# A change to a kernel

A Trainium2 kernel in raw Bass for eight cores. Each change is traced through the code before it is run; then its result is given, and at the end why.

## The inputs

From the reference program:

~~~python
kernel_name = 'mk_recurrent_d1_jaxref_2048_cb9241'
def setup_inputs(seed: int = 0):
    np.random.seed(seed)
    _w = jnp.asarray
    def _L0_attn_setup():
        import jax, jax.numpy as jnp
        import numpy as np
        B, L, DM, H, N = (4, 4096, 2048, 32, 128)
        HD = DM // H
        key = jax.random.key(seed)
        ks = jax.random.split(key, 6)
        x = jax.random.normal(ks[0], (B, L, DM), dtype=jnp.float32)
        Wx = jax.random.normal(ks[1], (DM, 2 * N + H), dtype=jnp.float32) * 0.02
        Wg = jax.random.normal(ks[2], (DM, DM), dtype=jnp.float32) * 0.02
        bg = jnp.zeros((DM,), dtype=jnp.float32)
        Wo = jax.random.normal(ks[3], (DM, DM), dtype=jnp.float32) * 0.02
        A = -1.0 + 0.1 * jax.random.normal(ks[4], (H, N), dtype=jnp.float32)
        Dp = jnp.ones((H,), dtype=jnp.float32)
        return {'x': x, 'Wx': Wx, 'Wg': Wg, 'bg': bg, 'Wo': Wo, 'A': A, 'Dp': Dp}
    _L0_attn_in = _L0_attn_setup()
    def _L0_ffn_setup():
        import jax, jax.numpy as jnp
        import numpy as np
        DIM = 2048
        INNER = 8192
        EPS_RMS = 1e-06
        EPS_Q = 1e-05
        def simple_rms_norm(x, dim):
            rms = jnp.sqrt(jnp.mean(x * x, axis=-1, keepdims=True) + EPS_RMS)
            return x / rms * dim ** (-0.5)
        def activation_quant(x):
            scale = 127.0 / jnp.clip(jnp.max(jnp.abs(x), axis=-1, keepdims=True), EPS_Q)
            return jnp.clip(jnp.round(x * scale), -128, 127) / scale
        def weight_quant(w):
            return jnp.sign(w) * jnp.mean(jnp.abs(w))
        def bit_linear(x, w, b, dim_in):
            x_norm = simple_rms_norm(x, dim_in)
            x_q = activation_quant(x_norm)
            w_q = weight_quant(w)
            return jnp.einsum('bsd,od->bso', x_q, w_q) + b
        key = jax.random.key(seed)
        k1, k2, k3, k4, k5 = jax.random.split(key, 5)
        bound1 = 1.0 / np.sqrt(DIM)
        bound2 = 1.0 / np.sqrt(INNER)
        return {'x': jax.random.normal(k1, (4, 2048, DIM), dtype=jnp.float32), 'w1': jax.random.uniform(k2, (INNER, DIM), jnp.float32, -bound1, bound1), 'b1': jax.random.uniform(k3, (INNER,), jnp.float32, -bound1, bound1), 'w2': jax.random.uniform(k4, (DIM, INNER), jnp.float32, -bound2, bound2), 'b2': jax.random.uniform(k5, (DIM,), jnp.float32, -bound2, bound2)}
    _L0_ffn_in = _L0_ffn_setup()
    _d = {
        "L0_attn_x": _L0_attn_in["x"],
        "L0_attn_Wx": _L0_attn_in["Wx"],
        "L0_attn_Wg": _L0_attn_in["Wg"],
        "L0_attn_bg": _L0_attn_in["bg"],
        "L0_attn_Wo": _L0_attn_in["Wo"],
        "L0_attn_A": _L0_attn_in["A"],
        "L0_attn_Dp": _L0_attn_in["Dp"],
        "L0_ffn_w1": _L0_ffn_in["w1"],
        "L0_ffn_b1": _L0_ffn_in["b1"],
        "L0_ffn_w2": _L0_ffn_in["w2"],
        "L0_ffn_b2": _L0_ffn_in["b2"],
    }
    _x0 = _d["L0_attn_x"]
    _d["L0_attn_x"] = jax.random.normal(jax.random.fold_in(jax.random.key(seed), 1), (4, 2048, 2048), dtype=_x0.dtype)
    del _x0
    return _d
~~~

## The kernel

This version passes the check below. Parts that the changes do not touch are left out, as marked.

~~~python
import numpy as np
import ml_dtypes
from contextlib import ExitStack
import concourse.bass as bass
import concourse.mybir as mybir
from concourse.bass_utils import run_bass_kernel_spmd
F32 = mybir.dt.float32
BF16 = mybir.dt.bfloat16
I32 = mybir.dt.int32
AF = mybir.ActivationFunctionType
ALU = mybir.AluOpType
AX = mybir.AxisListType
B_, T, D = 4, 2048, 2048
H, N, HD = 32, 128, 64
INNER = 8192
TOWN = 1024
NCORES = 8
SQD = float(np.sqrt(D))
MAGIC = 12582912.0
def build_program():
    nc = bass.Bass("TRN2", target_bir_lowering=False)
    def dram(name, shape, dt, kind="ExternalInput"):
        return nc.dram_tensor(name, shape, dt, kind=kind).ap()
    x_hbm = dram("x_sh", [T, D], F32)
# ... lines 25 to 33 left out
    w2_hbm = dram("w2blk", [64, 128, 2048], F32)
# ... lines 35 to 39 left out
    out_hbm = dram("out", [TOWN, D], F32, "ExternalOutput")
    S1_hbm = dram("S1sc", [8, 16, 128, 512], F32, "Internal")
    S2_hbm = dram("S2sc", [24, 128, 512], F32, "Internal")
    s_hbm = dram("ssc", [32, 128, 512], F32, "Internal")
    al2_hbm = dram("al2sc", [1, 128], F32, "Internal")
    EARLY = [[], [(0, 0), (0, 1)], [(0, 2)], [(0, 3), (1, 0)], [(0, 4), (1, 1), (1, 2)],
             [(0, 5), (1, 3), (1, 4)], [(0, 6), (1, 5), (1, 6)], [(0, 7), (1, 7)]]
    GROUPS = [g for tile in EARLY for g in tile] + [(ib, t) for ib in range(2, 16) for t in range(8)]
    BLOCK_END = [max(n for n, g in enumerate(GROUPS) if g[0] == ib) + 1 for ib in range(16)]
    def early_groups(L):
        first = sum(len(g) for g in EARLY[:L])
        return range(first, first + len(EARLY[L]))
    def other_tile(n):
        return 8 + (n - 16) // 2 if 16 <= n < 32 and n % 2 == 0 else None
    def proj_step(n):
        return n - 33 if 33 <= n < 37 else None
    def unit_of(n):
        return n - 38 if 38 <= n < 38 + 64 else None
    def gate_of(n):
        return n - 107 if 107 <= n < 123 else None
    with ExitStack() as ctx:
        base = nc.sbuf_base
        base = (base + 31) // 32 * 32
        def sb(name, at, cols, dt):
            return nc.alloc_sbuf_tensor_at(name, [128, cols], dt, offset=base + at)
        KB = 1024
# ... lines 66 to 73 left out
        a1col = sb("a1col", 1664, 24, F32)
        alphas = sb("alphas", 1760, 96, F32)
        aw1 = sb("aw1", 2176, 128, F32)
# ... lines 77 to 110 left out
        k2T = ([sb(f"k2T{i}", (6 + 16 * i) * KB, INNER, BF16) for i in range(4)]
               + [sb("k2T4", 158 * KB, INNER, BF16), sb("k2T5", 174 * KB, INNER, BF16),
                  sb("k2T6", 142 * KB, INNER, BF16), sb("k2T7", 190 * KB, INNER, BF16)])
        w2f = [sb(f"w2f{i}", (70 + 8 * i) * KB, 2048, F32) for i in range(3)]
        sg2 = [sb(f"sg2_{i}", (94 + 4 * i) * KB, 2048, BF16) for i in range(6)]
        b2B = sb("b2B_t", 118 * KB, D, F32)
        al2B = sb("al2B", 3584, 128, F32)
        zb = [sb(f"zb{i}", (126 + 2 * i) * KB, 512, F32) for i in range(8)]
        sin = [sb(f"sin{i}", (70 + 2 * i) * KB, 512, F32) for i in range(6)]
        xin = [sb(f"xin{i}", (82 + 2 * i) * KB, 512, F32) for i in range(6)]
        pm = ctx.enter_context(nc.psum_tensor("pm", [128, 4096], F32))
        pmb = pm.bitcast(BF16)
        def S(name):
            return ctx.enter_context(nc.semaphore(name))
# ... lines 125 to 148 left out
        q1_done, q2_done, tp_done, tev_done = S("q1_done"), S("q2_done"), S("tp_done"), S("tev_done")
        wo_in = [S(f"wo_in{i}") for i in range(2)]
        wo_done, sev_done = S("wo_done"), S("sev_done")
        s_out = [S(f"s_out{i}") for i in range(3)]
        w2_in = [S(f"w2_in{i}") for i in range(3)]
        sgn2, abs2, f2_done = S("sgn2"), S("abs2"), S("f2_done")
        ev2_dve, ev2_act = S("ev2_dve"), S("ev2_act")
        S2_out = [S(f"S2_out{i}") for i in range(8)]
        al2_v, al2_out, al2_in = S("al2_dve"), S("al2_out"), S("al2_in")
        b2_in = S("b2_in")
        z_in = [S(f"z_in{i}") for i in range(8)]
        s_in = [S(f"s_in{i}") for i in range(6)]
        xf_in = [S(f"xf_in{i}") for i in range(6)]
        fz_done, si_done, ms_done, ax_done = S("fz_done"), S("si_done"), S("ms_done"), S("ax_done")
        o_out = [S(f"o_out{i}") for i in range(8)]
        block = ctx.enter_context(nc.Block())
        def bank(b):
            return pm[:, b * 512:(b + 1) * 512]
        def bank_bf(b):
            return pmb[:, b * 1024:(b + 1) * 1024]
        def wo_of(t):
            return range((0, 10, 18, 25, 32)[min(t, 4)], (10, 18, 25, 32, 32)[min(t, 4)])
        def by_chunks(dst, i, half):
            return dst.rearrange("p (k t) -> p k t", k=16)[:, 8 * half:8 * half + 8, i * 128:(i + 1) * 128]
        def src_bank(b):
            return bank_bf(b).rearrange("p (k t) -> p k t", k=8)
        @block.sync
        def _(e):
            for q in range(64):
                if q >= 3:
                    e.wait_ge(sgn1, q - 2)
                    e.wait_ge(abs1, q - 2)
                e.dma_start(out=w1f[q % 3][:], in_=w1_hbm[q]).then_inc(w1_in[q % 3], 16)
            e.wait_ge(pg_done, 16)
            e.wait_ge(sf_done, 16)
            e.dma_start(out=b1B[:], in_=b1B_hbm).then_inc(b1_in, 16)
            e.wait_ge(sgn1, 64)
            e.wait_ge(abs1, 64)
            for t in range(8):
                for c in range(4):
                    if t == 0:
                        if c == 2:
                            e.wait_ge(f1_done, 128)
                        for i in range(4):
                            e.wait_ge(s1_out[i], 16 * (2 * (4 * c + 3) + 1))
                    if t >= 1:
                        e.wait_ge(q2_done, 8 * (t - 1) + 2 * c + 2)
                    if t == 1 and c == 0:
                        for i in range(4):
                            e.wait_ge(s1_out[i], 16 * 32)
                    e.dma_start(out=row[:, c * 2048:(c + 1) * 2048].rearrange("p (b i) -> p b i", b=4),
                                in_=S1_hbm[t, 4 * c:4 * c + 4].rearrange("b p i -> p b i")).then_inc(row_in[c], 16)
            e.wait_ge(z_done, 32)
            for q in range(64):
                if q >= 3:
                    e.wait_ge(sgn2, q - 2)
                    e.wait_ge(abs2, q - 2)
                e.dma_start(out=w2f[q % 3][:], in_=w2_hbm[q]).then_inc(w2_in[q % 3], 16)
                if q == 8:
                    e.wait_ge(q2_done, 64)
                    e.dma_start(out=b2B[:], in_=b2B_hbm).then_inc(b2_in, 16)
            e.wait_ge(al2_v, 1)
            e.dma_start(out=al2_hbm.rearrange("o p -> p o"), in_=alphas[:, 81:82]).then_inc(al2_out, 16)
            e.wait_ge(al2_out, 16)
            e.dma_start(out=al2B[:], in_=al2_hbm.broadcast_to([128, 128])).then_inc(al2_in, 16)
            e.wait_ge(sgn2, 64)
            e.wait_ge(abs2, 64)
            for i in range(3):
                e.wait_ge(s_out[i], 16 * (11, 11, 10)[i])
            for i in range(8):
                e.wait_ge(S2_out[i], 16 * 3)
            for v in range(32):
                db, t = v // 8, v % 8
                b, b6 = v % 8, v % 6
                if db < 3:
                    if v >= 8:
                        e.wait_ge(o_out[b], 16 * (v // 8))
                    e.dma_start(out=zb[b][:], in_=S2_hbm[v]).then_inc(z_in[b], 16)
                if v >= 6:
                    e.wait_ge(ms_done, v - 5)
                e.dma_start(out=sin[b6][:], in_=s_hbm[v]).then_inc(s_in[b6], 16)
                if v >= 6:
                    e.wait_ge(ax_done, v - 5)
                e.dma_start(out=xin[b6][:], in_=x_hbm[TOWN + t * 128:TOWN + (t + 1) * 128, db * 512:(db + 1) * 512]
                            ).then_inc(xf_in[b6], 16)
            for b in range(8):
                e.wait_ge(o_out[b], 16 * 4)
        @block.scalar
        def _(e):
            for dst, src in ((eyeb, eyeb_hbm), (At, At_hbm), (Dpc, Dpc_hbm), (bgc, bgc_hbm), (onehot, onehot_hbm)):
                e.dma_start(out=dst[:], in_=src).then_inc(const_in, 16)
            e.dma_start(out=maskc[:64], in_=maskc_hbm).then_inc(const_in, 16)
            def sign1(q):
                ib = q // 4
                if q % 4 == 0 and ib >= 2:
                    e.wait_ge(f1_done, BLOCK_END[ib - 2])
                e.wait_ge(w1_in[q % 3], 16 * (q // 3 + 1))
                e.activation(out=sl[ib % 2][:, (q % 4) * 2048:(q % 4 + 1) * 2048], in_=w1f[q % 3][:],
                             func=AF.Sign).then_inc(sgn1, 1)
            def store1(n):
                ib, t = GROUPS[n]
                e.wait_ge((ev1_dve, ev1_act)[n % 2], n // 2 + 1)
                e.dma_start(out=S1_hbm[t, ib], in_=ev1[n % 4][:]).then_inc(s1_out[n % 4], 16)
            def evict1(n):
                if n % 2:
                    e.wait_ge(f1_done, n + 1)
                    if n >= 4:
                        e.wait_ge(s1_out[n % 4], 16 * (n // 4))
                    e.activation(out=ev1[n % 4][:], in_=bank(n % 4), func=AF.Copy).then_inc(ev1_act, 1)
                    store1(n - 1)
                    store1(n)
            def own_sums(L):
                o = 24 * (L % 2)
                e.wait_ge(x_in[L % 2], 16 * (L // 2 + 1))
                if L >= 2:
                    e.wait_ge(tr_done, 2 * (L - 1))
                    e.wait_ge(nb_done, L - 1)
                e.activation(out=xnb[L % 2][:], in_=xt[L % 2][:], func=AF.Identity,
                             accum_out=ls[:, o:o + 1]).then_inc(ln_a, 1)
                e.wait_ge(ln_a, 2 * L + 1)
                e.activation(out=xnb[L % 2][:], in_=xt[L % 2][:], func=AF.Square,
                             accum_out=ls[:, o + 1:o + 2]).then_inc(ln_a, 1)
            def normed(L):
                o = 24 * (L % 2)
                e.wait_ge(nb_done, L + 1)
                if L >= 8:
                    e.wait_ge(tr_done, 2 * (L - 1))
                else:
                    e.wait_ge(ln_a, 2 * L + 2)
                e.activation(out=xnb[L % 2][:], in_=xt[L % 2][:], func=AF.Identity, scale=ls[:, o + 10:o + 11],
                             bias=ls[:, o + 12:o + 13]).then_inc(xn_done, 1)
            def evict_xn(L):
                e.wait_ge(tr_done, 2 * L + 1)
                e.activation(out=by_chunks(xnT_ow if L < 8 else xnT_ot, L % 8, 0), in_=src_bank(4),
                             func=AF.Copy).then_inc(evx_a, 1)
            own_sums(0)
            for L in range(8):
# ... lines 286 to 316 left out
            def unit(r):
                h, d, a = r // 2, d_t[r % 6], a_t[r % 3]
                e.wait_ge(dm_done, r + 1)
                e.activation(out=d[:], in_=d[:], func=AF.Ln, bias=1.0).then_inc(ln_done, 1)
                e.wait_ge(ln_done, r + 1)
                if r >= 3:
                    e.wait_ge(sc_done, r - 2)
                e.activation(out=a[:], in_=d[:], func=AF.Exp, scale=At[:, h:h + 1]).then_inc(ex_done, 1)
                e.wait_ge(ex_done, r + 1)
                e.activation(out=d[:], in_=d[:], func=AF.Square).then_inc(dd_done, 1)
            for n in range(16, 128):
# ... lines 328 to 340 left out
                if c is not None:
                    e.wait_ge(pg_done, c + 1)
                    if c >= 1:
                        e.wait_ge(yf_done, c)
                    e.activation(out=gt[:], in_=pm[:, 3072:4096], func=AF.Sigmoid, bias=bgc[:, c:c + 1]).then_inc(gt_done, 1)
                if n % 2 == 0 and n // 8 < 15:
                    sign1(4 * (n // 8 + 1) + (n % 8) // 2)
                evict1(n)
            def wo_evict(u):
                e.wait_ge(wo_done, u + 1)
                if u >= 3:
                    e.wait_ge(s_out[u % 3], 16 * (u // 3))
                e.activation(out=sev[u % 3][:], in_=bank(u % 4), func=AF.Copy).then_inc(sev_done, 1)
                e.wait_ge(sev_done, u + 1)
                e.dma_start(out=s_hbm[u], in_=sev[u % 3][:]).then_inc(s_out[u % 3], 16)
            for t in range(8):
                us = list(wo_of(t))
                for c in range(4):
                    n = 4 * t + c
                    rc = row[:, c * 2048:(c + 1) * 2048]
                    e.wait_ge(z_done, n + 1)
                    e.activation(out=rc, in_=rc, func=AF.Gelu).then_inc(ge_done, 1)
                for c in range(4):
                    n = 4 * t + c
# ... lines 365 to 380 left out
                if t == 7:
                    for q in range(2):
                        e.wait_ge(w2_in[q], 16)
                        e.activation(out=sg2[q][:], in_=w2f[q][:], func=AF.Sign).then_inc(sgn2, 1)
                for p in range(8):
                    n = 8 * t + p
                    e.wait_ge(tp_done, n + 1)
                    e.activation(out=k2T[t][:, p * 1024:(p + 1) * 1024], in_=bank_bf(4 + n % 2), func=AF.Copy).then_inc(tev_done, 1)
            for db in range(4):
                for q in range(16 * db + 5, min(64, 16 * db + 21)) if db else range(2, 21):
                    e.wait_ge(w2_in[q % 3], 16 * (q // 3 + 1))
                    if q < 6:
                        e.wait_ge(q2_done, 64)
                    else:
                        e.wait_ge(f2_done, 8 * (q - 5))
                    e.activation(out=sg2[q % 6][:], in_=w2f[q % 3][:], func=AF.Sign).then_inc(sgn2, 1)
                if db < 3:
                    for t in range(1, 8, 2):
                        v = 8 * db + t
                        e.wait_ge(f2_done, 8 * (16 * db + 15) + t + 1)
                        if v >= 8:
                            e.wait_ge(S2_out[v % 8], 16 * (v // 8))
                        else:
                            for i in range(2):
                                e.wait_ge(s_out[i], 16 * 11)
                        e.activation(out=zb[v % 8][:], in_=bank(t), func=AF.Copy).then_inc(ev2_act, 1)
            def store_out(v):
                e.wait_ge(ax_done, v + 1)
                e.dma_start(out=out_hbm[(v % 8) * 128:(v % 8 + 1) * 128, (v // 8) * 512:(v // 8 + 1) * 512],
                            in_=zb[v % 8][:]).then_inc(o_out[v % 8], 16)
            for v in range(32):
                e.wait_ge(fz_done, v + 1)
                e.activation(out=zb[v % 8][:], in_=zb[v % 8][:], func=AF.Silu).then_inc(si_done, 1)
                if v >= 3:
                    store_out(v - 3)
            for v in range(29, 32):
                store_out(v)
        @block.vector
        def _(e):
            ns = 0
            e.memset(onesf[:], 1.0).then_inc(ones_set, 1)
            def abs_sum1(q):
                e.wait_ge(w1_in[q % 3], 16 * (q // 3 + 1))
                e.reduce_sum(out=aw1[:, q:q + 1], in_=w1f[q % 3][:], axis=AX.X, apply_absolute_value=True).then_inc(abs1, 1)
            def evict1(n):
                if n % 2 == 0:
                    e.wait_ge(f1_done, n + 1)
                    if n >= 4:
                        e.wait_ge(s1_out[n % 4], 16 * (n // 4))
                    e.tensor_copy(ev1[n % 4][:], bank(n % 4)).then_inc(ev1_dve, 1)
            def evict_xn(L):
                e.wait_ge(tr_done, 2 * L + 2)
                e.tensor_copy(by_chunks(xnT_ow if L < 8 else xnT_ot, L % 8, 1), src_bank(5)).then_inc(evx_d, 1)
            def extremes(L):
                o = 24 * (L % 2)
                e.wait_ge(x_in[L % 2], 16 * (L // 2 + 1))
                e.reduce_max(out=ls[:, o + 2:o + 3], in_=xt[L % 2][:], axis=AX.X).then_inc(mm_done, 1)
                e.tensor_reduce(out=ls[:, o + 3:o + 4], in_=xt[L % 2][:], axis=AX.X, op=ALU.min).then_inc(mm_done, 1)
            extremes(0)
            for L in range(8):
                o = 24 * (L % 2)
                def c_(i, w=1):
                    return ls[:, o + i:o + i + w]
# ... lines 444 to 463 left out
                e.scalar_tensor_tensor(out=c_(14), in0=c_(2), scalar=c_(4), in1=c_(13), op0=ALU.subtract,
                                       op1=ALU.max).then_inc(st, 1)
                e.wait_ge(pw_done, L + 1)
                e.scalar_tensor_tensor(out=c_(12), in0=c_(4), scalar=-1.0, in1=c_(10), op0=ALU.mult,
# ... lines 468 to 518 left out
            def other_bias(L):
                o = 24 * (L % 2)
                e.wait_ge(pw_done, L + 1)
                e.scalar_tensor_tensor(out=ls[:, o + 12:o + 13], in0=ls[:, o + 4:o + 5], scalar=-1.0,
                                       in1=ls[:, o + 10:o + 11], op0=ALU.mult, op1=ALU.mult).then_inc(nb_done, 1)
            def project(p):
                idx = (2, 3, 0, 1)[p]
                c0 = idx * 512
                e.wait_ge(e_set, p + 1)
                e.tensor_copy(ehl[:64, c0:c0 + 512], etmp[:64]).then_inc(hi_set, 1)
                e.wait_ge(hi_set, p + 1)
                e.tensor_sub(ehl[32:64, c0:c0 + 512], etmp[32:64], ehl[32:64, c0:c0 + 512]).then_inc(lo_set, 1)
                if idx >= 2:
                    e.wait_ge(pC_done, p + 1)
                    e.tensor_copy(Cfm[:, p * 512:(p + 1) * 512], bank(6)).then_inc(C_set, 1)
            def product(r):
                if r == 0:
                    e.wait_ge(eB_set, 4)
                    e.wait_ge(pE_done, 4)
                if r >= 6:
                    if r % 2:
                        e.wait_ge(py_done, (r - 5) // 2)
                    else:
                        e.wait_ge(sc_done, r - 4)
                half = r % 2
                e.wait_ge(pu_done, r + 1)
                e.tensor_mul(d_t[r % 6][:], eB[:, half * TOWN:(half + 1) * TOWN], pm[:, 2048:3072]).then_inc(dm_done, 1)
            def scan(r):
                d = d_t[r % 6]
                e.wait_ge(ex_done, r + 1)
                e.wait_ge(dd_done, r + 1)
                if r % 2:
                    e.wait_ge(sc_done, r)
                e.tensor_tensor_scan(out=d[:], data0=a_t[r % 3][:], data1=d[:],
                                     initial=d_t[(r - 1) % 6][:, TOWN - 1:TOWN] if r % 2 else 0.0,
                                     op0=ALU.mult, op1=ALU.add).then_inc(sc_done, 1)
            for n in range(16, 128):
# ... lines 556 to 576 left out
                if c is not None:
# ... lines 578 to 583 left out
                    e.wait_ge(gt_done, c + 1)
                    e.tensor_mul(yfB[:, c * TOWN:(c + 1) * TOWN], sf[:], gt[:]).then_inc(yf_done, 1)
                if n % 2 == 0 and n // 8 < 15:
                    abs_sum1(4 * (n // 8 + 1) + (n % 8) // 2)
                evict1(n)
                if n == 120:
                    e.wait_ge(abs1, 64)
                    e.reduce_sum(out=alphas[:, 82:83], in_=aw1[:, 0:64], axis=AX.X).then_inc(al_v, 1)
            e.wait_ge(al_p, 1)
            e.tensor_scalar(out=a1col[:, 0:8], in0=qsm[:, 64:72], scalar1=bank(4)[:, 0:1],
# ... lines 594 to 596 left out
            for t in range(8):
# ... lines 598 to 602 left out
                for c in range(4):
                    e.wait_ge(ge_done, 4 * t + c + 1)
                    e.reduce_max(out=hs[:, 4 + c:5 + c], in_=row[:, c * 2048:(c + 1) * 2048], axis=AX.X,
                                 apply_absolute_value=True).then_inc(mx_done, 1)
                e.wait_ge(mx_done, 4 * t + 4)
                e.reduce_max(out=hs[:, 8:9], in_=hs[:, 4:8], axis=AX.X).then_inc(hst, 1)
                e.wait_ge(sq2_done, 4 * t + 4)
                e.reduce_sum(out=hs[:, 9:10], in_=hs[:, 0:4], axis=AX.X).then_inc(hst, 1)
                e.wait_ge(hst, 6 * t + 2)
                e.tensor_scalar(out=hs[:, 11:12], in0=hs[:, 9:10], scalar1=1.0, scalar2=1e-6 * INNER,
                                op0=ALU.mult, op1=ALU.add).then_inc(hst, 1)
                e.wait_ge(pw2_done, t + 1)
                e.tensor_scalar(out=a1col[:, 8 + t:9 + t], in0=hs[:, 8:9], scalar1=hs[:, 10:11], scalar2=1e-5,
                                op0=ALU.mult, op1=ALU.max).then_inc(hst, 1)
                e.wait_ge(hst, 6 * t + 4)
                e.reciprocal(out=hs[:, 12:13], in_=a1col[:, 8 + t:9 + t]).then_inc(hst, 1)
                e.wait_ge(hst, 6 * t + 5)
                e.tensor_scalar(out=hs[:, 13:14], in0=hs[:, 12:13], scalar1=127.0, scalar2=hs[:, 10:11],
# ... lines 621 to 630 left out
                            e.wait_ge(tp_done, n - 1)
                        e.tensor_scalar(out=k2c[p][:], in0=row[:, (2 * c + p) * 1024:(2 * c + p + 1) * 1024],
                                        scalar1=MAGIC, scalar2=None, op0=ALU.subtract).then_inc(q2_done, 1)
            for db in range(4):
                for q in range(16 * db + 5, min(64, 16 * db + 21)) if db else range(0, 21):
                    e.wait_ge(w2_in[q % 3], 16 * (q // 3 + 1))
                    e.reduce_sum(out=aw1[:, 64 + q:65 + q], in_=w2f[q % 3][:], axis=AX.X,
                                 apply_absolute_value=True).then_inc(abs2, 1)
                if db < 3:
                    for t in range(0, 8, 2):
                        v = 8 * db + t
                        e.wait_ge(f2_done, 8 * (16 * db + 15) + t + 1)
                        if v >= 8:
                            e.wait_ge(S2_out[v % 8], 16 * (v // 8))
                        else:
                            for i in range(2):
                                e.wait_ge(s_out[i], 16 * 11)
                        e.tensor_copy(zb[v % 8][:], bank(t)).then_inc(ev2_dve, 1)
            e.wait_ge(abs2, 64)
            e.reduce_sum(out=alphas[:, 81:82], in_=aw1[:, 64:128], axis=AX.X).then_inc(al2_v, 1)
            e.wait_ge(al2_in, 16)
            e.reduce_sum(out=alphas[:, 83:84], in_=al2B[:], axis=AX.X).then_inc(al2_v, 1)
            e.wait_ge(al2_v, 2)
            e.tensor_scalar(out=a1col[:, 16:24], in0=a1col[:, 8:16], scalar1=alphas[:, 83:84],
                            scalar2=1.0 / (127.0 * INNER * D), op0=ALU.mult, op1=ALU.mult).then_inc(al2_v, 1)
            e.wait_ge(al2_v, 3)
            e.wait_ge(b2_in, 16)
            def times_s(v):
                e.wait_ge(si_done, v + 1)
                e.wait_ge(s_in[v % 6], 16 * (v // 6 + 1))
                e.tensor_mul(zb[v % 8][:], zb[v % 8][:], sin[v % 6][:]).then_inc(ms_done, 1)
            for v in range(32):
                db, t = v // 8, v % 8
                if db < 3:
                    e.wait_ge(z_in[v % 8], 16 * (v // 8 + 1))
                    src = zb[v % 8][:]
                else:
                    e.wait_ge(f2_done, 8 * 63 + t + 1)
                    e.wait_ge(o_out[v % 8], 16 * (v // 8))
                    src = bank(t)
                e.scalar_tensor_tensor(out=zb[v % 8][:], in0=src, scalar=a1col[:, 16 + t:17 + t],
                                       in1=b2B[:, db * 512:(db + 1) * 512], op0=ALU.mult, op1=ALU.add).then_inc(fz_done, 1)
                if v >= 1:
                    times_s(v - 1)
            times_s(31)
        @block.tensor
        def _(e):
            def group1(n):
                ib, t = GROUPS[n]
                if n >= 4:
                    e.wait_ge((ev1_dve, ev1_act)[n % 2], n // 2 - 1)
                if ib < 2:
                    e.wait_ge(evk, 2 * (t + 1))
                for k in range(16):
                    if k % 4 == 0 and (n < 16 or t == 0):
                        e.wait_ge(sgn1, 4 * ib + k // 4 + 1)
                    m = e.matmul(bank(n % 4), k1T[:, k * TOWN + t * 128:k * TOWN + (t + 1) * 128],
                                 sl[ib % 2][:, k * 512:(k + 1) * 512], start=(k == 0), stop=(k == 15))
                m.then_inc(f1_done, 1)
            def turn(L):
                e.wait_ge(xn_done, L + 1)
                for half in range(2):
                    if L >= 1:
                        e.wait_ge((evx_a, evx_d)[half], L)
                    for k in range(8 * half, 8 * half + 8):
                        m = e.transpose(bank_bf(4 + half)[:, (k % 8) * 128:(k % 8 + 1) * 128],
                                        xnb[L % 2][:, k * 128:(k + 1) * 128], eyeb[:])
                    m.then_inc(tr_done, 1)
# ... lines 699 to 734 left out
            def spread(r):
                h, half = r // 2, r % 2
                if r == 0:
                    e.wait_ge(lo_set, 4)
                    e.wait_ge(sel_in, 32)
                else:
                    e.wait_ge(dm_done, r)
                for tc in range(2):
                    m = e.matmul(bank(4 + tc), bsel[:64, h * 128:(h + 1) * 128],
                                 ehl[:64, half * TOWN + tc * 512:half * TOWN + (tc + 1) * 512], start=True, stop=True)
                m.then_inc(pu_done, 1)
            def y_sum(h):
                if h == 0:
                    e.wait_ge(eB_set, 4)
                    e.wait_ge(e_set, 4)
                e.wait_ge(yp_done, h + 1)
                for tc in range(2):
                    m = e.matmul(bank(6 + tc)[:64], onehot[:, 31 - h:95 - h],
                                 d_t[(2 * h + 1) % 6][:, tc * 512:(tc + 1) * 512], start=(h == 0), stop=(h == H - 1))
                m.then_inc(py_done, 1)
# ... lines 755 to 773 left out
            for n in range(16, 128):
# ... lines 775 to 786 left out
                if n == 125:
                    e.wait_ge(sf_done, 16)
                    e.wait_ge(al_v, 1)
                    e.wait_ge(ones_set, 1)
                    e.matmul(bank(4)[:, 0:1], onesf[:], alphas[:, 82:83], start=True, stop=True).then_inc(al_p, 1)
            def wo_group(u):
                db, t = u // 8, u % 8
# ... lines 794 to 798 left out
                if t == 0:
                    e.wait_ge(wo_in[db % 2], 16 * (db // 2 + 1))
                if u >= 4:
                    e.wait_ge(sev_done, u - 3)
                for k in range(16):
                    m = e.matmul(bank(u % 4), yfB[:, k * TOWN + t * 128:k * TOWN + (t + 1) * 128],
                                 WoB[db % 2][:, k * 512:(k + 1) * 512], start=(k == 0), stop=(k == 15))
                m.then_inc(wo_done, 1)
            for t in range(8):
                for u in wo_of(t):
                    wo_group(u)
                for p in range(8):
                    n = 8 * t + p
                    e.wait_ge(q2_done, n + 1)
                    if n >= 2:
                        e.wait_ge(tev_done, n - 1)
                    if n == 0:
                        e.wait_ge(al_v, 2)
                    for k in range(8):
                        m = e.transpose(bank_bf(4 + n % 2)[:, k * 128:(k + 1) * 128], k2c[p % 2][:, k * 128:(k + 1) * 128], eyeb[:])
                    m.then_inc(tp_done, 1)
            for q in range(64):
                db, g = q // 16, q % 16
                e.wait_ge(sgn2, q + 1)
                for t in range(8):
                    if q == 0:
                        e.wait_ge(tev_done, 64)
                        e.wait_ge(sev_done, 32)
                    elif g == 0:
                        e.wait_ge((ev2_dve, ev2_act)[t % 2], 4 * (db - 1) + t // 2 + 1)
                    for c in range(4):
                        ic = 4 * g + c
                        m = e.matmul(bank(t), k2T[t][:, ic * 128:(ic + 1) * 128], sg2[q % 6][:, c * 512:(c + 1) * 512],
                                     start=(ic == 0), stop=(ic == 63))
                    m.then_inc(f2_done, 1)
        @block.gpsimd
        def _(e):
            def x_load(L):
                r0 = TOWN + L * 128 if L < 8 else (L - 8) * 128
                e.dma_start(out=xt[L % 2][:], in_=x_hbm[r0:r0 + 128, :]).then_inc(x_in[L % 2], 16)
            x_load(0)
            x_load(1)
# ... lines 841 to 864 left out
            def wg_load(c):
                e.dma_start(out=WgB[c % 3][:], in_=Wg_hbm[c]).then_inc(wg_in[c % 3], 16)
# ... lines 867 to 875 left out
            wg_load(2)
            def wo_load(db):
                if db >= 2:
                    e.wait_ge(wo_done, 8 * (db - 1))
                e.dma_start(out=WoB[db % 2].rearrange("p (k c) -> p k c", k=16),
                            in_=Wo_hbm[:, db * 512:(db + 1) * 512].rearrange("(k p) c -> p k c", p=128)
                            ).then_inc(wo_in[db % 2], 16)
            for c in range(3, 16):
                e.wait_ge(pg_done, c - 2)
# ... lines 885 to 899 left out
            for db in range(3):
                for t in range(8):
                    v = 8 * db + t
                    e.wait_ge((ev2_dve, ev2_act)[t % 2], 4 * db + t // 2 + 1)
                    e.dma_start(out=S2_hbm[v], in_=zb[v % 8][:]).then_inc(S2_out[v % 8], 16)
            for v in range(32):
                e.wait_ge(ms_done, v + 1)
                e.wait_ge(xf_in[v % 6], 16 * (v // 6 + 1))
                e.tensor_add(zb[v % 8][:], zb[v % 8][:], xin[v % 6][:]).then_inc(ax_done, 1)
    return nc
def host_inputs(full):
    x = np.asarray(full["L0_attn_x"], np.float32)
    Wx = np.asarray(full["L0_attn_Wx"], np.float32)
    WxP = np.concatenate([Wx[:, :N], Wx[:, 2 * N:], Wx[:, 2 * N:], Wx[:, N:2 * N]], axis=1)
    WxP = np.ascontiguousarray(WxP.reshape(16, 128, 320).transpose(1, 0, 2)).reshape(128, 16 * 320)
    Wg = np.asarray(full["L0_attn_Wg"], np.float32)
    Wgb = np.ascontiguousarray(Wg.reshape(16, 128, 16, 128).transpose(2, 1, 0, 3)).reshape(16, 128, 2048)
    bg = np.asarray(full["L0_attn_bg"], np.float32)
    Wo = np.ascontiguousarray(np.asarray(full["L0_attn_Wo"], np.float32))
    A = np.asarray(full["L0_attn_A"], np.float32)
    Dp = np.asarray(full["L0_attn_Dp"], np.float32)
    w1 = np.asarray(full["L0_ffn_w1"], np.float32)
    b1 = np.asarray(full["L0_ffn_b1"], np.float32)
    w2 = np.asarray(full["L0_ffn_w2"], np.float32)
    b2 = np.asarray(full["L0_ffn_b2"], np.float32)
    At = np.ascontiguousarray(A.T)
    Dpc = np.ascontiguousarray(np.repeat(Dp, HD).reshape(16, 128).T)
    bgc = np.ascontiguousarray(bg.reshape(16, 128).T)
    w1blk = np.ascontiguousarray(w1.reshape(16, 512, 4, 4, 128).transpose(0, 2, 4, 3, 1)).reshape(64, 128, 2048)
    w2blk = np.ascontiguousarray(w2.reshape(4, 512, 16, 4, 128).transpose(0, 2, 4, 3, 1)).reshape(64, 128, 2048)
    b1B = np.ascontiguousarray(np.broadcast_to(b1, (128, INNER)))
    b2B = np.ascontiguousarray(np.broadcast_to(b2, (128, D)))
    onehot = np.zeros((128, 95), np.float32)
    onehot[:, 31] = 1
    onehot[:, 63] = 1
    selst = np.zeros((64, 16, 128), ml_dtypes.bfloat16)
    for c in range(16):
        for p in range(128):
            h = (c * 128 + p) // HD
            selst[h, c, p] = 1
            selst[32 + h, c, p] = 1
    bsel = np.zeros((64, H, 128), ml_dtypes.bfloat16)
    for h in range(H):
        bsel[h, h, :] = 1
        bsel[32 + h, h, :] = 1
    eyeb = np.eye(128).astype(ml_dtypes.bfloat16)
    shared = dict(Wx=WxP, Wg=Wgb, bgc=bgc, Wo=Wo, At=At, Dpc=Dpc, w1blk=w1blk, b1B=b1B, w2blk=w2blk, b2B=b2B,
                  onehot=onehot, selst=selst.reshape(64, 16 * 128), bsel=bsel.reshape(64, H * 128), eyeb=eyeb)
    in_maps = []
    for c in range(NCORES):
        b, gg = c // 2, c % 2
        if gg == 1:
            xs = np.ascontiguousarray(x[b])
        else:
            xs = np.ascontiguousarray(
                np.concatenate([np.zeros((TOWN, D), np.float32), x[b, :TOWN]], axis=0))
        m = dict(shared)
        m["x_sh"] = xs
        m["maskc"] = np.full((64, 1), 0.0 if gg == 1 else -40.0, np.float32)
        in_maps.append(m)
    return in_maps
def assemble(results):
    out = np.empty((B_, T, D), np.float32)
    for c in range(NCORES):
        b, gg = c // 2, c % 2
        out[b, gg * TOWN:(gg + 1) * TOWN, :] = results[c]["out"]
    return out
def kernel(**inputs):
    in_maps = host_inputs(inputs)
    nc = build_program()
    res = run_bass_kernel_spmd(nc, in_maps, core_ids=list(range(NCORES)))
    return assemble(res.results)
~~~

## The check

Each version is built for the chip and then run in the instruction-level simulator with its race detector on. The run must end, and the outputs must be finite and agree with the reference within bounds. A version can fail by a data race, a semaphore race, a deadlock, NaN or inf, wrong values, a read of memory that it has not written, or a refusal by the build. The simulator fills memory that was never written with NaN and refuses most reads of bytes that still belong to an earlier tile.

## Change 1, to the kernel above

~~~diff
--- before.py
+++ after.py
@@ -57,6 +57,19 @@
         return n - 38 if 38 <= n < 38 + 64 else None
     def gate_of(n):
         return n - 107 if 107 <= n < 123 else None
+    ORDER2 = []
+    for q in range(64):
+        ORDER2.append((q, True, q < 48))
+        if 16 <= q < 48 and q % 2:
+            ORDER2.append((48 + (q - 16) // 2, False, True))
+    SIGNS2 = [sum(s for _, s, _ in ORDER2[:i + 1]) for i in range(len(ORDER2))]
+    SUMS2 = [sum(a for _, _, a in ORDER2[:i + 1]) for i in range(len(ORDER2))]
+    PLACE2 = {q: i for i, (q, sign, _) in enumerate(ORDER2) if sign}
+    LAST_SUM = max(i for i in range(len(ORDER2)) if ORDER2[i][2])
+    def sums_upto(q):
+        return [i for i in range(PLACE2[q] + 1) if ORDER2[i][2]]
+    def f2_tile_end(db, t):
+        return 8 * (16 * db + 15) + t + 1 if db < 3 else 8 * 60 + 4 * (t + 1)
     with ExitStack() as ctx:
         base = nc.sbuf_base
         base = (base + 31) // 32 * 32
@@ -115,9 +128,12 @@
         sg2 = [sb(f"sg2_{i}", (94 + 4 * i) * KB, 2048, BF16) for i in range(6)]
         b2B = sb("b2B_t", 118 * KB, D, F32)
         al2B = sb("al2B", 3584, 128, F32)
-        zb = [sb(f"zb{i}", (126 + 2 * i) * KB, 512, F32) for i in range(8)]
-        sin = [sb(f"sin{i}", (70 + 2 * i) * KB, 512, F32) for i in range(6)]
-        xin = [sb(f"xin{i}", (82 + 2 * i) * KB, 512, F32) for i in range(6)]
+        zb8 = [sb(f"zb{i}", (126 + 2 * i) * KB, 512, F32) for i in range(8)]
+        zb = zb8[:4]
+        sin = [sb(f"sin{i}", (134 + 2 * i) * KB, 512, F32) for i in range(2)]
+        xin = [sb(f"xin{i}", (138 + 2 * i) * KB, 512, F32) for i in range(2)]
+        sin8 = [sb(f"sin8_{i}", (70 + 2 * i) * KB, 512, F32) for i in range(8)]
+        xin8 = [sb(f"xin8_{i}", (86 + 2 * i) * KB, 512, F32) for i in range(4)]
         pm = ctx.enter_context(nc.psum_tensor("pm", [128, 4096], F32))
         pmb = pm.bitcast(BF16)
         def S(name):
@@ -156,16 +172,25 @@
         S2_out = [S(f"S2_out{i}") for i in range(8)]
         al2_v, al2_out, al2_in = S("al2_dve"), S("al2_out"), S("al2_in")
         b2_in = S("b2_in")
-        z_in = [S(f"z_in{i}") for i in range(8)]
-        s_in = [S(f"s_in{i}") for i in range(6)]
-        xf_in = [S(f"xf_in{i}") for i in range(6)]
+        z_in = [S(f"z_in{i}") for i in range(4)]
+        s_in = [S(f"s_in{i}") for i in range(2)]
+        xf_in = [S(f"xf_in{i}") for i in range(2)]
+        s8_in, x8_in = [S(f"s8_in{i}") for i in range(8)], [S(f"x8_in{i}") for i in range(8)]
         fz_done, si_done, ms_done, ax_done = S("fz_done"), S("si_done"), S("ms_done"), S("ax_done")
-        o_out = [S(f"o_out{i}") for i in range(8)]
+        o_out = [S(f"o_out{i}") for i in range(4)]
         block = ctx.enter_context(nc.Block())
         def bank(b):
             return pm[:, b * 512:(b + 1) * 512]
         def bank_bf(b):
             return pmb[:, b * 1024:(b + 1) * 1024]
+        def s_place(v):
+            return sin[v % 2] if v < 24 else sin8[v - 24]
+        def x_place(v):
+            return xin[v % 2] if v < 24 else xin8[v - 24] if v < 28 else (sin + xin)[v - 28]
+        def s_ready(v):
+            return (s_in[v % 2], 16 * (v // 2 + 1)) if v < 24 else (s8_in[v - 24], 16)
+        def x_ready(v):
+            return (xf_in[v % 2], 16 * (v // 2 + 1)) if v < 24 else (x8_in[v - 24], 16)
         def wo_of(t):
             return range((0, 10, 18, 25, 32)[min(t, 4)], (10, 18, 25, 32, 32)[min(t, 4)])
         def by_chunks(dst, i, half):
@@ -199,40 +224,50 @@
                     e.dma_start(out=row[:, c * 2048:(c + 1) * 2048].rearrange("p (b i) -> p b i", b=4),
                                 in_=S1_hbm[t, 4 * c:4 * c + 4].rearrange("b p i -> p b i")).then_inc(row_in[c], 16)
             e.wait_ge(z_done, 32)
-            for q in range(64):
-                if q >= 3:
-                    e.wait_ge(sgn2, q - 2)
-                    e.wait_ge(abs2, q - 2)
-                e.dma_start(out=w2f[q % 3][:], in_=w2_hbm[q]).then_inc(w2_in[q % 3], 16)
-                if q == 8:
+            def final_loads(v):
+                db, t = v // 8, v % 8
+                if v == 0:
+                    for i in range(8):
+                        e.wait_ge(S2_out[i], 16 * 3)
+                if db < 3:
+                    if v >= 4:
+                        e.wait_ge(o_out[v % 4], 16 * (v // 4))
+                    e.dma_start(out=zb[v % 4][:], in_=S2_hbm[v]).then_inc(z_in[v % 4], 16)
+                    if v >= 2:
+                        e.wait_ge(ms_done, v - 1)
+                elif v == 24:
+                    e.wait_ge(sgn2, 64)
+                e.dma_start(out=s_place(v)[:], in_=s_hbm[v]).then_inc(s_ready(v)[0], 16)
+                if 2 <= v < 24:
+                    e.wait_ge(ax_done, v - 1)
+                if v == 28:
+                    e.wait_ge(ax_done, 24)
+                e.dma_start(out=x_place(v)[:],
+                            in_=x_hbm[TOWN + t * 128:TOWN + (t + 1) * 128, db * 512:(db + 1) * 512]
+                            ).then_inc(x_ready(v)[0], 16)
+            vs = list(range(24))
+            for i, (q, sign, summed) in enumerate(ORDER2):
+                if i >= 3:
+                    e.wait_ge(sgn2, SIGNS2[i - 3])
+                    e.wait_ge(abs2, SUMS2[i - 3])
+                e.dma_start(out=w2f[i % 3][:], in_=w2_hbm[q]).then_inc(w2_in[i % 3], 16)
+                if i == 8:
                     e.wait_ge(q2_done, 64)
+                    for j in range(3):
+                        e.wait_ge(s_out[j], 16 * (11, 11, 10)[j])
                     e.dma_start(out=b2B[:], in_=b2B_hbm).then_inc(b2_in, 16)
-            e.wait_ge(al2_v, 1)
-            e.dma_start(out=al2_hbm.rearrange("o p -> p o"), in_=alphas[:, 81:82]).then_inc(al2_out, 16)
-            e.wait_ge(al2_out, 16)
-            e.dma_start(out=al2B[:], in_=al2_hbm.broadcast_to([128, 128])).then_inc(al2_in, 16)
-            e.wait_ge(sgn2, 64)
-            e.wait_ge(abs2, 64)
-            for i in range(3):
-                e.wait_ge(s_out[i], 16 * (11, 11, 10)[i])
-            for i in range(8):
-                e.wait_ge(S2_out[i], 16 * 3)
-            for v in range(32):
-                db, t = v // 8, v % 8
-                b, b6 = v % 8, v % 6
-                if db < 3:
-                    if v >= 8:
-                        e.wait_ge(o_out[b], 16 * (v // 8))
-                    e.dma_start(out=zb[b][:], in_=S2_hbm[v]).then_inc(z_in[b], 16)
-                if v >= 6:
-                    e.wait_ge(ms_done, v - 5)
-                e.dma_start(out=sin[b6][:], in_=s_hbm[v]).then_inc(s_in[b6], 16)
-                if v >= 6:
-                    e.wait_ge(ax_done, v - 5)
-                e.dma_start(out=xin[b6][:], in_=x_hbm[TOWN + t * 128:TOWN + (t + 1) * 128, db * 512:(db + 1) * 512]
-                            ).then_inc(xf_in[b6], 16)
-            for b in range(8):
-                e.wait_ge(o_out[b], 16 * 4)
+                if i == LAST_SUM + 2:
+                    e.wait_ge(al2_v, 1)
+                    e.dma_start(out=al2_hbm.rearrange("o p -> p o"), in_=alphas[:, 81:82]).then_inc(al2_out, 16)
+                    e.wait_ge(al2_out, 16)
+                    e.dma_start(out=al2B[:], in_=al2_hbm.broadcast_to([128, 128])).then_inc(al2_in, 16)
+                if q >= 53:
+                    for v in vs[2 * (q - 53):2 * (q - 53) + 2]:
+                        final_loads(v)
+            for v in range(22, 32):
+                final_loads(v)
+            for b in range(4):
+                e.wait_ge(o_out[b], 16 * 8)
         @block.scalar
         def _(e):
             for dst, src in ((eyeb, eyeb_hbm), (At, At_hbm), (Dpc, Dpc_hbm), (bgc, bgc_hbm), (onehot, onehot_hbm)):
@@ -386,34 +421,41 @@
                     n = 8 * t + p
                     e.wait_ge(tp_done, n + 1)
                     e.activation(out=k2T[t][:, p * 1024:(p + 1) * 1024], in_=bank_bf(4 + n % 2), func=AF.Copy).then_inc(tev_done, 1)
+            def store_out(v):
+                e.wait_ge(ax_done, v + 1)
+                e.dma_start(out=out_hbm[(v % 8) * 128:(v % 8 + 1) * 128, (v // 8) * 512:(v // 8 + 1) * 512],
+                            in_=zb[v % 4][:]).then_inc(o_out[v % 4], 16)
+            def silu(v):
+                e.wait_ge(fz_done, v + 1)
+                e.activation(out=zb[v % 4][:], in_=zb[v % 4][:], func=AF.Silu).then_inc(si_done, 1)
             for db in range(4):
                 for q in range(16 * db + 5, min(64, 16 * db + 21)) if db else range(2, 21):
-                    e.wait_ge(w2_in[q % 3], 16 * (q // 3 + 1))
+                    i = PLACE2[q]
+                    e.wait_ge(w2_in[i % 3], 16 * (i // 3 + 1))
                     if q < 6:
                         e.wait_ge(q2_done, 64)
                     else:
                         e.wait_ge(f2_done, 8 * (q - 5))
-                    e.activation(out=sg2[q % 6][:], in_=w2f[q % 3][:], func=AF.Sign).then_inc(sgn2, 1)
+                    e.activation(out=sg2[q % 6][:], in_=w2f[i % 3][:], func=AF.Sign).then_inc(sgn2, 1)
+                    if q >= 54:
+                        for v in (2 * (q - 54), 2 * (q - 54) + 1):
+                            silu(v)
+                            if v >= 2:
+                                store_out(v - 2)
                 if db < 3:
                     for t in range(1, 8, 2):
                         v = 8 * db + t
-                        e.wait_ge(f2_done, 8 * (16 * db + 15) + t + 1)
+                        e.wait_ge(f2_done, f2_tile_end(db, t))
                         if v >= 8:
                             e.wait_ge(S2_out[v % 8], 16 * (v // 8))
                         else:
                             for i in range(2):
                                 e.wait_ge(s_out[i], 16 * 11)
-                        e.activation(out=zb[v % 8][:], in_=bank(t), func=AF.Copy).then_inc(ev2_act, 1)
-            def store_out(v):
-                e.wait_ge(ax_done, v + 1)
-                e.dma_start(out=out_hbm[(v % 8) * 128:(v % 8 + 1) * 128, (v // 8) * 512:(v // 8 + 1) * 512],
-                            in_=zb[v % 8][:]).then_inc(o_out[v % 8], 16)
-            for v in range(32):
-                e.wait_ge(fz_done, v + 1)
-                e.activation(out=zb[v % 8][:], in_=zb[v % 8][:], func=AF.Silu).then_inc(si_done, 1)
-                if v >= 3:
-                    store_out(v - 3)
-            for v in range(29, 32):
+                        e.activation(out=zb8[v % 8][:], in_=bank(t), func=AF.Copy).then_inc(ev2_act, 1)
+            for v in range(20, 32):
+                silu(v)
+                store_out(v - 2)
+            for v in range(30, 32):
                 store_out(v)
         @block.vector
         def _(e):
@@ -631,21 +673,23 @@
                             e.wait_ge(tp_done, n - 1)
                         e.tensor_scalar(out=k2c[p][:], in0=row[:, (2 * c + p) * 1024:(2 * c + p + 1) * 1024],
                                         scalar1=MAGIC, scalar2=None, op0=ALU.subtract).then_inc(q2_done, 1)
-            for db in range(4):
-                for q in range(16 * db + 5, min(64, 16 * db + 21)) if db else range(0, 21):
-                    e.wait_ge(w2_in[q % 3], 16 * (q // 3 + 1))
-                    e.reduce_sum(out=aw1[:, 64 + q:65 + q], in_=w2f[q % 3][:], axis=AX.X,
+            done = 0
+            for db in range(3):
+                for i in sums_upto(16 * db + 20)[done:]:
+                    q = ORDER2[i][0]
+                    e.wait_ge(w2_in[i % 3], 16 * (i // 3 + 1))
+                    e.reduce_sum(out=aw1[:, 64 + q:65 + q], in_=w2f[i % 3][:], axis=AX.X,
                                  apply_absolute_value=True).then_inc(abs2, 1)
-                if db < 3:
-                    for t in range(0, 8, 2):
-                        v = 8 * db + t
-                        e.wait_ge(f2_done, 8 * (16 * db + 15) + t + 1)
-                        if v >= 8:
-                            e.wait_ge(S2_out[v % 8], 16 * (v // 8))
-                        else:
-                            for i in range(2):
-                                e.wait_ge(s_out[i], 16 * 11)
-                        e.tensor_copy(zb[v % 8][:], bank(t)).then_inc(ev2_dve, 1)
+                    done += 1
+                for t in range(0, 8, 2):
+                    v = 8 * db + t
+                    e.wait_ge(f2_done, f2_tile_end(db, t))
+                    if v >= 8:
+                        e.wait_ge(S2_out[v % 8], 16 * (v // 8))
+                    else:
+                        for i in range(2):
+                            e.wait_ge(s_out[i], 16 * 11)
+                    e.tensor_copy(zb8[v % 8][:], bank(t)).then_inc(ev2_dve, 1)
             e.wait_ge(abs2, 64)
             e.reduce_sum(out=alphas[:, 81:82], in_=aw1[:, 64:128], axis=AX.X).then_inc(al2_v, 1)
             e.wait_ge(al2_in, 16)
@@ -657,18 +701,18 @@
             e.wait_ge(b2_in, 16)
             def times_s(v):
                 e.wait_ge(si_done, v + 1)
-                e.wait_ge(s_in[v % 6], 16 * (v // 6 + 1))
-                e.tensor_mul(zb[v % 8][:], zb[v % 8][:], sin[v % 6][:]).then_inc(ms_done, 1)
+                e.wait_ge(*s_ready(v))
+                e.tensor_mul(zb[v % 4][:], zb[v % 4][:], s_place(v)[:]).then_inc(ms_done, 1)
             for v in range(32):
                 db, t = v // 8, v % 8
                 if db < 3:
-                    e.wait_ge(z_in[v % 8], 16 * (v // 8 + 1))
-                    src = zb[v % 8][:]
+                    e.wait_ge(z_in[v % 4], 16 * (v // 4 + 1))
+                    src = zb[v % 4][:]
                 else:
-                    e.wait_ge(f2_done, 8 * 63 + t + 1)
-                    e.wait_ge(o_out[v % 8], 16 * (v // 8))
+                    e.wait_ge(f2_done, f2_tile_end(3, t))
+                    e.wait_ge(o_out[v % 4], 16 * (v // 4))
                     src = bank(t)
-                e.scalar_tensor_tensor(out=zb[v % 8][:], in0=src, scalar=a1col[:, 16 + t:17 + t],
+                e.scalar_tensor_tensor(out=zb[v % 4][:], in0=src, scalar=a1col[:, 16 + t:17 + t],
                                        in1=b2B[:, db * 512:(db + 1) * 512], op0=ALU.mult, op1=ALU.add).then_inc(fz_done, 1)
                 if v >= 1:
                     times_s(v - 1)
@@ -817,20 +861,26 @@
                     for k in range(8):
                         m = e.transpose(bank_bf(4 + n % 2)[:, k * 128:(k + 1) * 128], k2c[p % 2][:, k * 128:(k + 1) * 128], eyeb[:])
                     m.then_inc(tp_done, 1)
-            for q in range(64):
+            def group2(q, t):
                 db, g = q // 16, q % 16
+                if q == 0:
+                    e.wait_ge(tev_done, 64)
+                    e.wait_ge(sev_done, 32)
+                elif g == 0:
+                    e.wait_ge((ev2_dve, ev2_act)[t % 2], 4 * (db - 1) + t // 2 + 1)
+                for c in range(4):
+                    ic = 4 * g + c
+                    m = e.matmul(bank(t), k2T[t][:, ic * 128:(ic + 1) * 128], sg2[q % 6][:, c * 512:(c + 1) * 512],
+                                 start=(ic == 0), stop=(ic == 63))
+                m.then_inc(f2_done, 1)
+            for q in range(60):
                 e.wait_ge(sgn2, q + 1)
                 for t in range(8):
-                    if q == 0:
-                        e.wait_ge(tev_done, 64)
-                        e.wait_ge(sev_done, 32)
-                    elif g == 0:
-                        e.wait_ge((ev2_dve, ev2_act)[t % 2], 4 * (db - 1) + t // 2 + 1)
-                    for c in range(4):
-                        ic = 4 * g + c
-                        m = e.matmul(bank(t), k2T[t][:, ic * 128:(ic + 1) * 128], sg2[q % 6][:, c * 512:(c + 1) * 512],
-                                     start=(ic == 0), stop=(ic == 63))
-                    m.then_inc(f2_done, 1)
+                    group2(q, t)
+            e.wait_ge(sgn2, 64)
+            for t in range(8):
+                for q in range(60, 64):
+                    group2(q, t)
         @block.gpsimd
         def _(e):
             def x_load(L):
@@ -901,11 +951,11 @@
                 for t in range(8):
                     v = 8 * db + t
                     e.wait_ge((ev2_dve, ev2_act)[t % 2], 4 * db + t // 2 + 1)
-                    e.dma_start(out=S2_hbm[v], in_=zb[v % 8][:]).then_inc(S2_out[v % 8], 16)
+                    e.dma_start(out=S2_hbm[v], in_=zb8[v % 8][:]).then_inc(S2_out[v % 8], 16)
             for v in range(32):
                 e.wait_ge(ms_done, v + 1)
-                e.wait_ge(xf_in[v % 6], 16 * (v // 6 + 1))
-                e.tensor_add(zb[v % 8][:], zb[v % 8][:], xin[v % 6][:]).then_inc(ax_done, 1)
+                e.wait_ge(*x_ready(v))
+                e.tensor_add(zb[v % 4][:], zb[v % 4][:], x_place(v)[:]).then_inc(ax_done, 1)
     return nc
 def host_inputs(full):
     x = np.asarray(full["L0_attn_x"], np.float32)
~~~

### Trace

1. The hunks in the diff's order.
 - Helpers: `ORDER2`, `SIGNS2`, `SUMS2`, `PLACE2`, `LAST_SUM`, `sums_upto` and `f2_tile_end` define a new stream of w2 blocks.
 - Buffers: `zb8` at 126–142 KB, with `zb` its first four; `sin` at 134 and 136 KB, `xin` at 138 and 140 KB; `sin8` at 70–86 KB, `xin8` at 86–94 KB.
 - Semaphores: `z_in` 8 to 4, `s_in` and `xf_in` 6 to 2, `o_out` 8 to 4, plus `s8_in` and `x8_in`, 8 each.
 - Place and ready helpers for s and x.
 - SP: the w2 loop runs over `ORDER2`, with `final_loads` inside it; the alpha exchange and the s_out waits move.
 - ACT: signs use slot `i % 3`; silu and stores start at q = 54; evictions go to `zb8`.
 - DVE: sums follow `sums_upto`; the final pass uses four `zb`.
 - PE: `group2`, with the last four q done per tile.
 - Pool: S2 stores come from `zb8`; the adds use the new places.

2. The order list by hand. For q = 0..16 there is one entry each, so i = q. After q = 17 comes `(48, False, True)` at i = 18, so q = 18 sits at i = 19. Each odd q from 17 to 47 adds one entry, 16 in all, for 80 entries. The extra after q is 48 + (q − 16)//2: q = 25 gives 52, q = 27 gives 53, q = 47 gives 63. Summed entries are 48 + 16 = 64, so `abs2` still reaches 64 and every aw1 column 64..127 is written. `LAST_SUM` is the entry for 63 at i = 63, and q = 48 with its sign is at i = 64. The counts agree.

3. Is a w2f slot overwritten while in use? Load i waits for `sgn2 >= SIGNS2[i - 3]` and `abs2 >= SUMS2[i - 3]`. ACT signs in ascending q and DVE sums in list order, so those prefix counts name exactly the readers of entry i − 3. Load 19, for q = 18, goes to slot 1 after entry 16 (q = 16) has been signed and summed: `SIGNS2[16]` = 17, `SUMS2[16]` = 17. The reader waits for `w2_in[i % 3]` at 16·(i//3 + 1), and no later load on that semaphore is issued before a reader of the earlier one has passed its wait. The Trainium skill says only the full 16 of a DMA means its data landed, and these waits ask for full multiples. This closes.

4. Does the moved s_out wait at i = 8 stall? Load 8 needs `sgn2 >= 6`, which ACT reaches only after its t loop, where all 32 `wo_evict` calls are issued. Counts per slot are 11, 11, 10, matching `(11, 11, 10)`. `q2_done` 64 was waited for in the same place before. Nothing here depends on SP going further.

5. The new overlaps. `zb8[4..7]` share bytes with `sin` and `xin`. The first write through the new names is in `final_loads`, and `final_loads(0)` first runs `e.wait_ge(S2_out[i], 16 * 3)` for all eight i, so every S2 store from `zb8` has completed. That guard covers the bytes. It also makes the position of the call matter: the wait needs all 24 evictions.

6. At which entry is `final_loads(0)` first called? The line in the loop is `if q >= 53:` followed by `for v in vs[2 * (q - 53):2 * (q - 53) + 2]:`. The loop variable is the q of the entry, from `for i, (q, sign, summed) in enumerate(ORDER2)`. The condition does not mention `sign`. The sum-only entries carry q = 48..63 as well. From step 2, before q = 27 there are 27 ordinary entries and 5 extras (after 17, 19, 21, 23, 25), so q = 27 is at i = 32 and `(53, False, True)` at i = 33. At i = 33 the test 53 >= 53 holds, and `vs[0:2]` gives v = 0 and 1. So the call comes at i = 33, not at the signed q = 53 at i = 69.

7. Can the wait at i = 33 be met? It needs `S2_out[0] >= 48`, three stores of tiles v = 0, 8, 16. The store of v = 16 on Pool waits for `ev2_dve` at 4·2 + 0 + 1 = 9. That eviction on DVE waits for `f2_tile_end(2, 0)` = 8·47 + 1 = 377. PE increments `f2_done` eight times per q, so 377 needs `group2(47, 0)`, behind `e.wait_ge(sgn2, 48)`. The 48th sign is q = 47, whose place is 47 + 15 = 62, and ACT waits for `w2_in[2]` at 16·(62//3 + 1) = 336. Load 62 is issued by SP, after the block at i = 33 in the same stream. SP has issued loads 0..33 only; slot 2 has had i = 2, 5, ..., 32, eleven loads, so `w2_in[2]` stops at 176.

8. Could another stream supply these loads or raise `S2_out`? The w2f loads appear only in this SP loop, and `S2_out` is raised only by the Pool loop with `zb8`. The left-out lines precede these loops on their engines, and the passing version's counts for both semaphores start at zero. The cycle is SP waiting for Pool, Pool for DVE, DVE for PE, PE for ACT, and ACT for SP's later loads.

9. Does SP reach i = 33 without an earlier failure? Load 33 needs `SIGNS2[30]` = 26, the sign of q = 25. ACT's q = 25 needs `f2_done >= 160`, that is q up to 19 on PE. That needs the db = 0 evictions at q = 16, which depend on `f2_tile_end(0, t)` and s_out, all available. DVE in db = 0 does entries 0..22 (`PLACE2[20]` = 22), then evicts; ACT signs to q = 20, then evicts its odd banks. `zb8[v % 8]` and the bank parities match as before. Both continue, so SP arrives at i = 33.

10. Remaining places, briefly. The PE tail gives `f2_tile_end(3, t)` = 480 + 4(t + 1), and 60·8 = 480, so it matches four increments per tile. Evictions before it use 8 per q. `sin8` and `xin8` lie over w2f, and v = 24 waits for `sgn2` 64, while sums are finished by then. The semaphore total is unchanged: 16 removed and 16 added. The tiles end at 142 KB and 94 KB, inside ranges already used, so no space is added.

11. Weighing. The `w2f` slot reuse, the w2 counts and the overlaps close. The forecast is that SP stops at i = 33 in `final_loads(0)` on every schedule, holding back load 62 on which the awaited S2 stores depend; no race or build fault was found ahead of it. The run is expected to hang.

Verdict before the run: it deadlocks (chance of passing: 3 in 100).

### Result

The version deadlocked.

~~~text
DeadlockException: Deadlock detected!
simulate(): machine quiescent with 5 timeline(s) still parked — deadlock:
  Core 0: PL waits for DVE, DVE waits for SP, SP waits for PL.
  Core 0: PL is stuck at I-12502 (EventSemaphore, just before kernel.py:954): ev2_dve (Sem190) is 4 and must be >= 5. DVE I-4871 (TensorCopy, kernel.py:692) would add 1, but comes 28 instructions after I-4843, where DVE is stuck; 7 more instructions would add to it.
  Core 0: DVE is stuck at I-4843 (EventSemaphore, just before kernel.py:681): w2_in1 (Sem185) is 176 and must be >= 192. SP I-546 (DMACopy, kernel.py:253) would add 16, but comes 16 instructions after I-530, where SP is stuck; 15 more instructions would add to it.
  Core 0: SP is stuck at I-530 (EventSemaphore, just after kernel.py:253): S2_out0 (Sem192) is 16 and must be >= 48. PL I-12503 (DMACopy, kernel.py:954) would add 16, but comes 1 instruction after I-12502, where PL is stuck; 1 more instruction would add to it.
  Core 0: ACT is stuck at I-2790 (EventSemaphore, just before kernel.py:439): w2_in1 (Sem185) is 176 and must be >= 192. SP I-546 (DMACopy, kernel.py:253) would add 16, but comes 16 instructions after I-530, where SP is stuck; 15 more instructions would add to it.
  Core 0: PE is stuck at I-11062 (EventSemaphore, just before kernel.py:873): sgn2 (Sem187) is 28 and must be >= 29. ACT I-2792 (Activation, kernel.py:439) would add 1, but comes 2 instructions after I-2790, where ACT is stuck; 35 more instructions would add to it.
~~~

## Trying a fix

Step 6 found it: the sum-only q = 53 calls `final_loads(0)` at i = 33. SP stops at `S2_out0` 16 of 48, so load 34 never comes and `w2_in1` stays at 176 of 192 for DVE and ACT. Only signed entries may place final loads.

~~~diff
--- before.py
+++ after.py
@@ -262,5 +262,5 @@
                     e.wait_ge(al2_out, 16)
                     e.dma_start(out=al2B[:], in_=al2_hbm.broadcast_to([128, 128])).then_inc(al2_in, 16)
-                if q >= 53:
+                if sign and q >= 53:
                     for v in vs[2 * (q - 53):2 * (q - 53) + 2]:
                         final_loads(v)
~~~

The first call moves to i = 69, after loads through signed q = 53; tiles 16 to 23 need signs only through q = 52. Each of v = 0 to 21 is then loaded once, and v = 22 to 31 follow the loop. At q = 54 and later SP waits on silu and stores whose signs use blocks already loaded. The wait for `al2_v` at i = 65 needs signs only through q = 47 and sums through the entry at i = 63. The hidden risk is a race among the shared buffers, which no printed order shows. Chance of passing: 88 in 100.

The patched version passed the check.

The run confirms that SP gets past entry 33, every wait is met, and the race detector found nothing; the version was not run on a chip. The patch cures the fault and gives up no part of the change: final loads still start inside the w2 loop, now at the signed q = 53. "which no printed order shows" is false of the shared buffers: `S2_out`, `ms_done`, `ax_done` and `o_out` order the `zb`, `sin` and `xin` places, and `sgn2` and `abs2` order `sin8` and `xin8` after the reads of `w2f`.

## Why change 1 failed

The deciding rule comes from the code: a wait in SP's stream holds back all of SP's later loads, so whatever it waits for may depend on no SP load that comes after the wait. Before the change the final loads and their waits for `S2_out` came after the whole w2 loop, so no w2 load stood behind them. A chip would hang too; the Trainium skill's page on hangs names unsatisfiable waits as a cause.

The trace in hindsight. The forecast was right. Steps 6 and 7 decided it.

Step 8 is false in "DVE for PE": at the stop DVE waits directly for SP, in its db = 1 sums, at entry 34. ACT waits for the same load.

Step 1 is false in a detail that does not matter here: silu starts at q = 54, but `if v >= 2:` puts the first store at q = 55.

Step 7's numbers for v = 16 (9, 377, place 62, 336) recount correctly, but the run stops earlier, at the store of v = 8.

Step 4 rests partly on left-out lines, since the calls of `wo_evict` are not printed. The first result settles that SP gets past i = 8 and reaches i = 33, as step 9 said. The trace named no second fault, and the patched version showed none.

To carry over. When a loop is reordered so that extra entries carry later index values early, check every condition on that index at its new position, and test whether a blocking wait it triggers needs loads the same queue issues afterwards.
